# Top-8 max and max-index instructions added after expert selection in the first router

A Trainium2 kernel in raw Bass, reviewed for correctness before it was run.

## The reference

~~~python
import numpy as np
import jax
import jax.numpy as jnp
def _softmax(x, axis=-1):
    return jax.nn.softmax(x, axis=axis)
def _gelu(x):
    return jax.nn.gelu(x, approximate=True)
def _silu(x):
    return jax.nn.silu(x)
def _sigmoid(x):
    return jax.nn.sigmoid(x)
def _layernorm(x, axis=-1, eps=1e-05):
    m = jnp.mean(x, axis=axis, keepdims=True)
    v = jnp.var(x, axis=axis, keepdims=True)
    return (x - m) / jnp.sqrt(v + eps)
def _scatter_add(tgt, idx, src, axis=0):
    return tgt.at[idx].add(src)
def _segment_sum(src, seg, n):
    return jax.ops.segment_sum(src, seg, n)
kernel_name = 'mk_early_fusion_d2_tok_img768_r4_703fcb'
def setup_inputs(seed: int=0):
    np.random.seed(seed)
    _w = jnp.asarray
    def _rec_inputs():
        import jax
        import jax.numpy as jnp
        _rk = jax.random.key(seed)
        x = -0.000356955 + 1 * jax.random.normal(jax.random.fold_in(_rk, 1), (16, 3, 96, 96), jnp.float32)
        txt = 0.000370516 + 0.554004 * jax.random.normal(jax.random.fold_in(_rk, 2), (16, 32, 192), jnp.float32)
        return (x, txt)
    x, txt = _rec_inputs()
    def _L0_tok_setup():
        import jax, jax.numpy as jnp
        import numpy as np
        PATCH = 16
        EMB = 192
        key = jax.random.key(seed)
        k1, k2 = jax.random.split(key)
        x = jax.random.normal(k1, (128, 3, 224, 224), dtype=jnp.float32)
        W = jax.random.normal(k2, (EMB, PATCH * PATCH * 3), dtype=jnp.float32) * 0.02
        return {'x': x, 'W': W}
    _L0_tok_all = _L0_tok_setup()
    _L0_tok_in = {k: v for k, v in _L0_tok_all.items() if k in ('W',)}
    del _L0_tok_all
    def _L0_attn_setup():
        import jax, jax.numpy as jnp
        import numpy as np
        N_HEAD = 12
        N_EMBD = 192
        BLOCK = 512
        THETA = 10000.0
        def _rope_tables(head_dim, end, theta=THETA):
            half = head_dim // 2
            freqs = 1.0 / theta ** (jnp.arange(0, head_dim, 2, dtype=jnp.float32) / head_dim)
            t = jnp.arange(end, dtype=jnp.float32)
            ang = jnp.outer(t, freqs)
            return (jnp.cos(ang), jnp.sin(ang))
        def _apply_rope(x, cos, sin):
            B, H, T, hd = x.shape
            xr = x.reshape(B, H, T, hd // 2, 2)
            x0, x1 = (xr[..., 0], xr[..., 1])
            c = cos[None, None, :T, :]
            s = sin[None, None, :T, :]
            o0 = x0 * c - x1 * s
            o1 = x0 * s + x1 * c
            return jnp.stack([o0, o1], axis=-1).reshape(B, H, T, hd)
        key = jax.random.key(seed)
        ks = jax.random.split(key, 9)
        B, T, C = (2, 512, N_EMBD)
        std = 0.02
        return {'x': jax.random.normal(ks[0], (B, T, C), jnp.float32), 'norm_scale': jnp.ones((C,), jnp.float32), 'norm_bias': jnp.zeros((C,), jnp.float32), 'W_attn': jax.random.normal(ks[1], (C, 3 * C), jnp.float32) * std, 'b_attn': jax.random.normal(ks[2], (3 * C,), jnp.float32) * std, 'W_proj': jax.random.normal(ks[3], (C, C), jnp.float32) * std, 'b_proj': jax.random.normal(ks[4], (C,), jnp.float32) * std, 'sinks': jax.random.normal(ks[5], (N_HEAD,), jnp.float32) * 0.5, 'rezero': jax.random.normal(ks[6], (1,), jnp.float32) * 0.1}
    _L0_attn_all = _L0_attn_setup()
    _L0_attn_in = {k: v for k, v in _L0_attn_all.items() if k in ('norm_scale', 'norm_bias', 'W_attn', 'b_attn', 'W_proj', 'b_proj', 'sinks', 'rezero')}
    del _L0_attn_all
    def _L0_ffn_setup():
        import jax, jax.numpy as jnp
        import numpy as np
        D_MODEL = 192
        N_EXPERTS = 16
        TOP_K = 2
        D_FF = 4 * D_MODEL
        B, L = (4, 512)
        key = jax.random.key(seed)
        ks = jax.random.split(key, 6)
        s_in = 1.0 / np.sqrt(D_MODEL)
        s_ff = 1.0 / np.sqrt(D_FF)
        x = jax.random.normal(ks[0], (B, L, D_MODEL), dtype=jnp.float32)
        Wr = jax.random.uniform(ks[1], (N_EXPERTS, D_MODEL), jnp.float32, -s_in, s_in)
        W1 = jax.random.uniform(ks[2], (N_EXPERTS, D_MODEL, D_FF), jnp.float32, -s_in, s_in)
        b1 = jax.random.uniform(ks[3], (N_EXPERTS, D_FF), jnp.float32, -s_in, s_in)
        W2 = jax.random.uniform(ks[4], (N_EXPERTS, D_FF, D_MODEL), jnp.float32, -s_ff, s_ff)
        b2 = jax.random.uniform(ks[5], (N_EXPERTS, D_MODEL), jnp.float32, -s_ff, s_ff)
        return {'x': x, 'Wr': Wr, 'W1': W1, 'b1': b1, 'W2': W2, 'b2': b2}
    _L0_ffn_all = _L0_ffn_setup()
    _L0_ffn_in = {k: v for k, v in _L0_ffn_all.items() if k in ('Wr', 'W1', 'b1', 'W2', 'b2')}
    del _L0_ffn_all
    def _L1_attn_setup():
        import jax, jax.numpy as jnp
        import numpy as np
        ALPHA = 0.35
        def _round_ln_pow2(x):
            y = jnp.floor(jnp.log2(x))
            up = x - 2.0 ** y > 2.0 ** (y + 1.0) - x
            return 2.0 ** (y + up.astype(x.dtype))
        key = jax.random.key(seed)
        k1, k2, k3, k4, k5 = jax.random.split(key, 5)
        B, N, C = (64, 197, 192)
        return {'x': jax.random.normal(k1, (B, N, C), dtype=jnp.float32), 'qkv_weight': jax.random.normal(k2, (3 * C, C), dtype=jnp.float32) * 0.02, 'qkv_bias': jax.random.normal(k3, (3 * C,), dtype=jnp.float32) * 0.02, 'proj_weight': jax.random.normal(k4, (C, C), dtype=jnp.float32) * 0.02, 'proj_bias': jax.random.normal(k5, (C,), dtype=jnp.float32) * 0.02}
    _L1_attn_all = _L1_attn_setup()
    _L1_attn_in = {k: v for k, v in _L1_attn_all.items() if k in ('qkv_weight', 'qkv_bias', 'proj_weight', 'proj_bias')}
    del _L1_attn_all
    def _L1_ffn_setup():
        import jax, jax.numpy as jnp
        import numpy as np
        H = 192
        R = 64
        E = 8
        B, S = (8, 512)
        key = jax.random.key(seed)
        ks = jax.random.split(key, 10)
        s_in = 1.0 / np.sqrt(H)
        s_r = 1.0 / np.sqrt(R)
        return {'x': jax.random.normal(ks[0], (B, S, H), dtype=jnp.float32), 'enc_w': jax.random.uniform(ks[1], (H, R), jnp.float32, -s_in, s_in), 'enc_b': jax.random.uniform(ks[2], (R,), jnp.float32, -s_in, s_in), 'sw_w': jax.random.uniform(ks[3], (R, E), jnp.float32, -s_r, s_r), 'sw_b': jax.random.uniform(ks[4], (E,), jnp.float32, -s_r, s_r), 'w1': jax.random.uniform(ks[5], (E, H, R), jnp.float32, -s_in, s_in), 'b1': jax.random.uniform(ks[6], (E, R), jnp.float32, -s_in, s_in), 'w2': jax.random.uniform(ks[7], (E, R, H), jnp.float32, -s_r, s_r), 'b2': jax.random.uniform(ks[8], (E, H), jnp.float32, -s_r, s_r)}
    _L1_ffn_all = _L1_ffn_setup()
    _L1_ffn_in = {k: v for k, v in _L1_ffn_all.items() if k in ('enc_w', 'enc_b', 'sw_w', 'sw_b', 'w1', 'b1', 'w2', 'b2')}
    del _L1_ffn_all
    return {'x': x, 'txt': txt, 'L0_tok_W': _L0_tok_in['W'], 'L0_attn_norm_scale': _L0_attn_in['norm_scale'], 'L0_attn_norm_bias': _L0_attn_in['norm_bias'], 'L0_attn_W_attn': _L0_attn_in['W_attn'], 'L0_attn_b_attn': _L0_attn_in['b_attn'], 'L0_attn_W_proj': _L0_attn_in['W_proj'], 'L0_attn_b_proj': _L0_attn_in['b_proj'], 'L0_attn_sinks': _L0_attn_in['sinks'], 'L0_attn_rezero': _L0_attn_in['rezero'], 'L0_ffn_Wr': _L0_ffn_in['Wr'], 'L0_ffn_W1': _L0_ffn_in['W1'], 'L0_ffn_b1': _L0_ffn_in['b1'], 'L0_ffn_W2': _L0_ffn_in['W2'], 'L0_ffn_b2': _L0_ffn_in['b2'], 'L1_attn_qkv_weight': _L1_attn_in['qkv_weight'], 'L1_attn_qkv_bias': _L1_attn_in['qkv_bias'], 'L1_attn_proj_weight': _L1_attn_in['proj_weight'], 'L1_attn_proj_bias': _L1_attn_in['proj_bias'], 'L1_ffn_enc_w': _L1_ffn_in['enc_w'], 'L1_ffn_enc_b': _L1_ffn_in['enc_b'], 'L1_ffn_sw_w': _L1_ffn_in['sw_w'], 'L1_ffn_sw_b': _L1_ffn_in['sw_b'], 'L1_ffn_w1': _L1_ffn_in['w1'], 'L1_ffn_b1': _L1_ffn_in['b1'], 'L1_ffn_w2': _L1_ffn_in['w2'], 'L1_ffn_b2': _L1_ffn_in['b2']}
def reference(x, txt, L0_tok_W, L0_attn_norm_scale, L0_attn_norm_bias, L0_attn_W_attn, L0_attn_b_attn, L0_attn_W_proj, L0_attn_b_proj, L0_attn_sinks, L0_attn_rezero, L0_ffn_Wr, L0_ffn_W1, L0_ffn_b1, L0_ffn_W2, L0_ffn_b2, L1_attn_qkv_weight, L1_attn_qkv_bias, L1_attn_proj_weight, L1_attn_proj_bias, L1_ffn_enc_w, L1_ffn_enc_b, L1_ffn_sw_w, L1_ffn_sw_b, L1_ffn_w1, L1_ffn_b1, L1_ffn_w2, L1_ffn_b2):
    import jax
    import jax.numpy as jnp
    def _L0_tok_ref(x, W):
        import jax, jax.numpy as jnp
        import numpy as np
        PATCH = 16
        EMB = 192
        B, C, H, Wd = x.shape
        p = PATCH
        hp, wp = (H // p, Wd // p)
        num_patches = hp * wp
        xp = x.reshape(B, C, hp, p, wp, p).transpose(0, 1, 2, 4, 3, 5)
        xp = xp.reshape(B, C, num_patches, p, p).transpose(0, 2, 1, 3, 4)
        xp = xp.reshape(B, num_patches, C * p * p)
        return jnp.einsum('bnf,ef->bne', xp, W)
    def _L0_attn_ref(x, norm_scale, norm_bias, W_attn, b_attn, W_proj, b_proj, sinks, rezero):
        import jax, jax.numpy as jnp
        import numpy as np
        N_HEAD = 12
        N_EMBD = 192
        BLOCK = 512
        THETA = 10000.0
        def _rope_tables(head_dim, end, theta=THETA):
            half = head_dim // 2
            freqs = 1.0 / theta ** (jnp.arange(0, head_dim, 2, dtype=jnp.float32) / head_dim)
            t = jnp.arange(end, dtype=jnp.float32)
            ang = jnp.outer(t, freqs)
            return (jnp.cos(ang), jnp.sin(ang))
        def _apply_rope(x, cos, sin):
            B, H, T, hd = x.shape
            xr = x.reshape(B, H, T, hd // 2, 2)
            x0, x1 = (xr[..., 0], xr[..., 1])
            c = cos[None, None, :T, :]
            s = sin[None, None, :T, :]
            o0 = x0 * c - x1 * s
            o1 = x0 * s + x1 * c
            return jnp.stack([o0, o1], axis=-1).reshape(B, H, T, hd)
        B, T, C = x.shape
        H = N_HEAD
        hd = C // H
        xn = norm_scale * x + norm_bias
        qkv = xn @ W_attn + b_attn
        q, k, v = jnp.split(qkv, 3, axis=-1)
        q = q.reshape(B, T, H, hd).transpose(0, 2, 1, 3)
        k = k.reshape(B, T, H, hd).transpose(0, 2, 1, 3)
        v = v.reshape(B, T, H, hd).transpose(0, 2, 1, 3)
        cos, sin = _rope_tables(hd, T)
        q = _apply_rope(q, cos, sin)
        k = _apply_rope(k, cos, sin)
        scale = 1.0 / jnp.sqrt(jnp.float32(hd))
        att = jnp.einsum('bhqd,bhkd->bhqk', q, k) * scale
        causal = jnp.tril(jnp.ones((T, T), dtype=bool))
        att = jnp.where(causal[None, None], att, -jnp.inf)
        sink_col = jnp.broadcast_to(sinks.reshape(1, H, 1, 1), (B, H, T, 1))
        att = jnp.concatenate([sink_col, att], axis=-1)
        att = jax.nn.softmax(att, axis=-1)[..., 1:]
        y = jnp.einsum('bhqk,bhkd->bhqd', att, v)
        y = y.transpose(0, 2, 1, 3).reshape(B, T, C)
        y = (y @ W_proj + b_proj) * rezero
        return y
    def _L0_ffn_ref(x, Wr, W1, b1, W2, b2):
        import jax, jax.numpy as jnp
        import numpy as np
        D_MODEL = 192
        N_EXPERTS = 16
        TOP_K = 2
        D_FF = 4 * D_MODEL
        B, L = (4, 512)
        logits = jnp.einsum('bld,ed->ble', x, Wr)
        probs = jax.nn.softmax(logits, axis=-1)
        top_p, top_idx = jax.lax.top_k(probs, TOP_K)
        gating = jnp.sum(jax.nn.one_hot(top_idx, N_EXPERTS, dtype=probs.dtype) * top_p[..., None], axis=-2)
        gate_e = jnp.moveaxis(gating, -1, 0)
        def step(y, params):
            W1e, b1e, W2e, b2e, ge = params
            h = jax.nn.gelu(jnp.einsum('bld,df->blf', x, W1e) + b1e, approximate=False)
            out = jnp.einsum('blf,fd->bld', h, W2e) + b2e
            return (y + ge[..., None] * out, None)
        y0 = jnp.zeros_like(x)
        y, _ = jax.lax.scan(step, y0, (W1, b1, W2, b2, gate_e))
        return x + y
    def _L1_attn_ref(x, qkv_weight, qkv_bias, proj_weight, proj_bias):
        import jax, jax.numpy as jnp
        import numpy as np
        ALPHA = 0.35
        def _round_ln_pow2(x):
            y = jnp.floor(jnp.log2(x))
            up = x - 2.0 ** y > 2.0 ** (y + 1.0) - x
            return 2.0 ** (y + up.astype(x.dtype))
        B, N, C = x.shape
        num_heads = 12
        head_dim = C // num_heads
        scale = head_dim ** (-0.5)
        global_max_x = jnp.abs(x).max(axis=(0, 1))
        max_weight = jnp.abs(qkv_weight).max(axis=0)
        channel_scale = _round_ln_pow2(global_max_x ** ALPHA / max_weight ** (1.0 - ALPHA))
        x_smoothed = x / channel_scale[None, None, :]
        weight_smoothed = qkv_weight * channel_scale[None, :]
        h = jnp.einsum('bnc,mc->bnm', x_smoothed, weight_smoothed) + qkv_bias
        qkv = h.reshape(B, N, 3, num_heads, head_dim).transpose(2, 0, 3, 1, 4)
        q, k, v = (qkv[0], qkv[1], qkv[2])
        attn = jnp.einsum('bhnd,bhmd->bhnm', q, k) * scale
        attn = jax.nn.softmax(attn, axis=-1)
        out = jnp.einsum('bhnm,bhmd->bhnd', attn, v)
        out = out.transpose(0, 2, 1, 3).reshape(B, N, C)
        out = jnp.einsum('bnc,mc->bnm', out, proj_weight) + proj_bias
        return out
    def _L1_ffn_ref(x, enc_w, enc_b, sw_w, sw_b, w1, b1, w2, b2):
        import jax, jax.numpy as jnp
        import numpy as np
        H = 192
        R = 64
        E = 8
        B, S = (8, 512)
        b, s, d = x.shape
        xt = x.reshape(-1, d)
        x_enc = xt @ enc_w + enc_b
        route_prob = jax.nn.softmax(x_enc @ sw_w + sw_b, axis=-1)
        route_prob_max = jnp.max(route_prob, axis=-1)
        routes = jnp.argmax(route_prob, axis=-1)
        onehot = jax.nn.one_hot(routes, E, dtype=xt.dtype)
        h = jnp.einsum('td,edr->ter', xt, w1) + b1[None]
        h = jax.nn.gelu(h, approximate=False)
        h = h * onehot[..., None]
        out = jnp.einsum('ter,erd->td', h, w2) + onehot @ b2
        out = out * route_prob_max[:, None]
        return out.reshape(b, s, d)
    h = _L0_tok_ref(x, L0_tok_W)
    h = jnp.concatenate([h, txt], axis=1)
    h = h + _L0_attn_ref(_layernorm(h, axis=-1), L0_attn_norm_scale, L0_attn_norm_bias, L0_attn_W_attn, L0_attn_b_attn, L0_attn_W_proj, L0_attn_b_proj, L0_attn_sinks, L0_attn_rezero)
    h = h + _L0_ffn_ref(_layernorm(h, axis=-1), L0_ffn_Wr, L0_ffn_W1, L0_ffn_b1, L0_ffn_W2, L0_ffn_b2)
    h = h + _L1_attn_ref(_layernorm(h, axis=-1), L1_attn_qkv_weight, L1_attn_qkv_bias, L1_attn_proj_weight, L1_attn_proj_bias)
    h = h + _L1_ffn_ref(_layernorm(h, axis=-1), L1_ffn_enc_w, L1_ffn_enc_b, L1_ffn_sw_w, L1_ffn_sw_b, L1_ffn_w1, L1_ffn_b1, L1_ffn_w2, L1_ffn_b2)
    return h
_drawn_inputs = setup_inputs
def setup_inputs(seed=0):
    import zlib
    import numpy as np
    out = dict(_drawn_inputs(seed))
    spreads = {'L0_attn_norm_scale': (1.0, 0.6), 'L0_attn_norm_bias': (0.0, 0.8)}
    factors = {'L0_attn_W_attn': 8.0,
     'L0_attn_b_attn': 8.0,
     'L0_attn_W_proj': 8.0,
     'L0_attn_b_proj': 8.0,
     'L0_attn_sinks': 8.0,
     'L0_ffn_b1': 8.0,
     'L0_ffn_b2': 8.0,
     'L1_attn_qkv_weight': 8.0,
     'L1_attn_qkv_bias': 8.0,
     'L1_attn_proj_weight': 7.617,
     'L1_attn_proj_bias': 11.945,
     'L1_ffn_enc_b': 39.406,
     'L1_ffn_sw_b': 4.061,
     'L1_ffn_b1': 64.0,
     'L1_ffn_b2': 6.217,
     'L1_ffn_w1': 5.777,
     'L1_ffn_w2': 4.775}
    for name, (base, spread) in spreads.items():
        noise = np.random.default_rng([zlib.crc32(name.encode()), seed]).standard_normal(out[name].shape)
        drawn = base * np.exp(spread * noise) if base else spread * noise
        out[name] = jnp.asarray(drawn.astype(out[name].dtype))
    for name, factor in factors.items():
        out[name] = (out[name] * factor).astype(out[name].dtype)
    return out
~~~

## The kernel before

This version passed the check below.

Parts that the change does not touch are left out, as marked.

~~~python
from contextlib import ExitStack
import concourse.bass as bass
from concourse import mybir
ALU = mybir.AluOpType
ACT = mybir.ActivationFunctionType
F32 = mybir.dt.float32
BF16 = mybir.dt.bfloat16
U32 = mybir.dt.uint32
I32 = mybir.dt.int32
AX_X = mybir.AxisListType.X
P = 128
B = 16
NPATCH = 36
NTXT = 32
T = NPATCH + NTXT
C = 192
C1 = C - P
C2 = C // 2
HEADS = 12
HD = C // HEADS
SLOT = 32
NG = HEADS // 4
PF = 6
TOK = B * T
NT = -(-TOK // P)
TOKP = NT * P
LASTN = TOK - (NT - 1) * P
HALFB = B // 2
HALFC = HALFB * NPATCH
E0, F0 = 16, 768
E1, R1 = 8, 64
FC = F0 // P
RC = E1 * R1 // P
TOPK = 2
S = P
NBLK = (TOPK * TOK + E0 * (S - 1)) // S
NPICK = TOPK * NT
MAXB = -(-TOK // S)
ROUND = 12582912.0
EPS = 1e-5
MASKED = -1.0e30
UPS = [(0, 384), (384, 768), (768, TOK)]
TURNS = [("x", 0), ("x", 1), ("x", 2), ("x", 3), ("x", 4), ("x", 5), ("n", 0), ("x", 6), ("n", 1), ("x", 7), ("n", 2),
         ("x", 8), ("n", 3), ("n", 4), ("n", 5), ("n", 6), ("n", 7), ("n", 8)]
TURN_AT = {turn: pos for pos, turn in enumerate(TURNS)}
H_BANK = [3, 4, 6, 3, 4, 6, 6, 6, 6]
QK_BANK = {1: 5}
TURN_BANK = {("x", 1): 3, ("x", 2): 4, ("n", 8): 3}
def rows_of(i):
    return P if i < NT - 1 else LASTN
def cols_of(i):
    return slice(i * P, i * P + rows_of(i))
# ... lines 53 to 65 left out
def fusion_kernel(nc, t, out):
    with ExitStack() as ctx:
        def sb(name, shape, dt=F32):
            return ctx.enter_context(nc.sbuf_tensor(name, shape, dt))
        def sem(name):
            return ctx.enter_context(nc.semaphore(name))
        bank = [ctx.enter_context(nc.psum_tensor(f"bank{i}", [P, 512], F32)) for i in range(4)]
        quad = ctx.enter_context(nc.psum_tensor("quad", [P, 4, 512], F32))
# ... lines 74 to 116 left out
        encT = sb("encT", [R1 + 1, TOKP])
        r1, r2, r3 = (sb(f"route{i}", [P, NT, E0]) for i in range(3))
        one_hot1 = sb("one_hot1", [P, NT, E1])
        oneT, oneM16 = sb("oneT", [E1, TOKP]), sb("oneM16", [E1, TOKP], BF16)
# ... lines 121 to 144 left out
        wt = [sb(f"wt{i}", [P, NBLK]) for i in range(4)]
        row_in, row_out = sb("row_in", [P, NBLK], U32), sb("row_out", [P, NBLK], U32)
        idx_in = [sb(f"idx_in{i}", [P, 1], U32) for i in range(2)]
        idx_out = [sb(f"idx_out{i}", [P, 1], U32) for i in range(2)]
        xg = [sb(f"xg{i}", [P, C]) for i in range(2)]
        xs0 = [sb(f"xs0_{i}", [P, S]) for i in range(2)]
# ... lines 151 to 174 left out
        (rs_step, xn_done, nx_done, turn_ps, turn_sb, qk_ps, rope_mul, qk_done, qT_ps, kT_ps,
         qT_sb, kT_sb, v_ps, v_sb, s_ps, max_done, m_ps, q2_done, sT_ps, exp_done, pv_ps, pvs_sb, pvT_ps, rden_done, o_done,
         oT_ps, oT_sb, y_ps, h_done, hadd_done, moe_add) = (sem(x) for x in (
# ... lines 178 to 180 left out
             "moe_add"))
        (log_ps, route_step, route_exp, pick_done, count_ps, sort_step, who_ready, named_done, slot_known, who_ps, rows_ready,
         idx_set, xg_ps, xs_sb, hid_ps, hid_sb, blk_ps, ys_done) = (sem(x) for x in (
             "log_ps", "route_step", "route_exp", "pick_done", "count_ps", "sort_step", "who_ready", "named_done",
             "slot_known", "who_ps", "rows_ready", "idx_set", "xg_ps", "xs_sb", "hid_ps", "hid_sb", "blk_ps", "ys_done"))
        (enc_ps, enc_sb, log1_ps, r1_step, r1_exp, one_done, gate_done, oneT_ps, oneM_sb, oneT_sb, up_ps, gm_sb, f_ps,
# ... lines 187 to 189 left out
        ln_rows = nc.dram_tensor("ln_rows", (TOK, C), F32, kind="Internal").ap()
        PADROW = TOPK * TOKP
        y_rows = nc.dram_tensor("y_rows", (PADROW + NBLK * S, C), F32, kind="Internal").ap()
# ... lines 193 to 212 left out
        QKV_IN, ATTN_IN, LATE_IN = 16 * len(qkv_consts), 16 * len(attn_consts), 16 * len(late_consts)
        POOL_FILLS, DVE_FILLS, CONSTS = 8, 8, 3
        LNS = [(0, 4), (4, NT - 1)]
# ... lines 216 to 223 left out
        def positive(x):
            return not isinstance(x, int) or x > 0
        block = ctx.enter_context(nc.Block())
        @block.sync
        def _(sp):
# ... lines 229 to 410 left out
        def _(act):
            def keep_turn(l, turn):
# ... lines 413 to 415 left out
                if l == 0 and kind == "x":
                    nc.scalar.activation(XT0[:, cols_of(i)], src[:, 0:n], ACT.Identity, bias=ln0[:, 1:2], scale=ln0[:, 0:1])
                    nc.scalar.activation(XT1[0:C1, cols_of(i)], src[0:C1, P:P + n], ACT.Identity, bias=ln1[:, 1:2],
                                         scale=ln1[:, 0:1]).then_inc(turn_sb, 1)
                else:
                    nc.scalar.copy(XT0[:, cols_of(i)], src[:, 0:n])
                    nc.scalar.copy(XT1[0:C1, cols_of(i)], src[0:C1, P:P + n]).then_inc(turn_sb, 1)
# ... lines 423 to 430 left out
            def attention(l):
                KW = T + 1 if l == 0 else T
# ... lines 433 to 507 left out
            act.wait_ge(route_step, 2)
            nc.scalar.activation(r1[:, :, :], r1[:, :, :], ACT.Exp).then_inc(route_exp, 1)
            def keep_block(m, k):
                j, p, u = blk(m, k)
# ... lines 512 to 540 left out
            act.wait_ge(r1_step, 3)
            nc.scalar.activation(r3[:, :, 0:E1], r1[:, :, 0:E1], ACT.Exp).then_inc(r1_exp, 1)
            for g in range(3):
                act.wait_ge(oneT_ps, g + 1)
# ... lines 545 to 553 left out
        def _(dve):
            def row_stats(phase, i):
                n, kind, k = rows_of(i), phase % 2, tile_no(phase // 2, i)
                if k > 1:
                    dve.wait_ge(stats_done[kind], k - 1)
                nc.vector.bn_stats(stats[0:n, kind, :], h[0:n, i, :]).then_inc(bn_done[kind], 1)
                dve.wait_ge(bn_done[kind], k)
                nc.vector.bn_aggr(mv[0:n, phase, i, :], stats[0:n, kind, :]).then_inc(stats_done[kind], 1)
            def normalise(phase, i, signal):
                n = rows_of(i)
                dve.wait_ge(stats_done[phase % 2], tile_no(phase // 2, i))
                dve.wait_ge(rstd_done[phase % 2], tile_no(phase // 2, i))
                nc.vector.tensor_scalar(xn_all[0:n, i, :], h[0:n, i, :], mv[0:n, phase, i, 0:1], rstd[0:n, phase, i:i + 1],
                                        ALU.subtract, ALU.mult).then_inc(signal, 1)
            def attention(l):
                KW = T + 1 if l == 0 else T
                def first_norm(i):
                    if l:
                        dve.wait_ge(turn_ps, turn_no(0, ("n", i)))
                        dve.wait_ge(ln_stored, 16 * (len(LNS) + 1))
                    normalise(2 * l, i, xn_done)
                def second_norm(i):
                    dve.wait_ge(turn_ps, turn_no(l, ("x", i)))
                    normalise(2 * l + 1, i, nx_done)
                def add_picks(i):
                    n = rows_of(i)
                    dve.wait_ge(hadd_done, i + 1)
                    dve.wait_ge(picks_in[i], 16 * TOPK)
                    for k in range(TOPK):
                        nc.vector.scalar_tensor_tensor(h[0:n, i, :], yk[k][0:n, i, :], gates[0:n, k, i:i + 1], h[0:n, i, :],
                                                       ALU.mult, ALU.add).then_inc(moe_add, 1)
                        dve.wait_ge(moe_add, TOPK * i + k + 1)
                def arrive(i):
                    if l:
                        add_picks(i)
                    else:
                        dve.wait_ge(h_sb, i + 1)
                    row_stats(2 * l, i)
                def rope(i):
                    n = rows_of(i)
                    dve.wait_ge(qk_ps, tile_no(l, i))
                    src = bank[QK_BANK.get(i, 1)][0:n, 0:2 * C]
                    x = src.rearrange("p (h d) -> p h d", d=HD)
                    if l == 1:
                        dve.wait_ge(kT_ps, tile_no(1, i) - 2)
                        nc.vector.tensor_copy(qks[0:n, i % 2, :, 0:HD], x).then_inc(qk_done, 1)
                        return
                    if i:
                        dve.wait_ge(qk_done, i)
                    nc.vector.tensor_tensor(rope_a[0:n, :, :], x, rope_in[0:n, i, 0, :].unsqueeze(1)
                                            .to_broadcast([n, 2 * HEADS, HD]), ALU.mult)
                    pairs = src.rearrange("p (h i two) -> p h i two", i=HD // 2, two=2)
                    nc.vector.tensor_tensor(
                        rope_b[0:n, :, :].rearrange("p h (i two) -> p h i two", two=2), pairs[:, :, :, ::-1],
                        rope_in[0:n, i, 1, :].rearrange("p (i two) -> p i two", two=2).unsqueeze(1)
                        .to_broadcast([n, 2 * HEADS, HD // 2, 2]), ALU.mult).then_inc(rope_mul, 1)
                def row_max(b):
                    dve.wait_ge(s_ps, batch_no(l, b))
                    if batch_no(l, b) > 2:
                        dve.wait_ge(m_ps, batch_no(l, b) - 2)
                    raw = quad[0:T, :, 0:NG * KW].rearrange("p j (g k) -> p j g k", k=KW)
                    nc.vector.tensor_reduce(mslot[:, b % 2, :, :, HD].rearrange("p g j -> p j g"), raw, AX_X,
                                            ALU.max).then_inc(max_done, 1)
                def put_max(b):
                    dve.wait_ge(m_ps, batch_no(l, b))
                    if batch_no(l, b) > 2:
                        dve.wait_ge(sT_ps, batch_no(l, b) - 2)
                    dve.wait_ge(qT_sb, tile_no(l, last_tile(b)))
                    nc.vector.tensor_tensor(q2[:, b % 2, :, :], bank[4][:, 0:NG * T].rearrange("p (g q) -> p g q", g=NG),
                                            qT[:, :, batch_cols(b)], ALU.add).then_inc(q2_done, 1)
                def divide(b):
                    dve.wait_ge(pvT_ps, batch_no(l, b))
                    x = bank[3][0:T, 0:NG * P].rearrange("p (h d) -> p h d", d=SLOT)
                    nc.vector.reciprocal(rden[:, b % 2, :], x[:, :, HD]).then_inc(rden_done, 1)
                    dve.wait_ge(rden_done, batch_no(l, b))
                    if batch_no(l, b) > 2:
                        dve.wait_ge(oT_ps, batch_no(l, b) - 2)
                    nc.vector.tensor_tensor(o[:, b % 2, :].rearrange("p (h d) -> p h d", d=HD), x[:, :, 0:HD],
                                            rden[:, b % 2, :].unsqueeze(2).to_broadcast([T, HEADS, HD]),
                                            ALU.mult).then_inc(o_done, 1)
                def residual(i):
                    n = rows_of(i)
                    y = bank[1 if i == NT - 1 else 2]
                    y = y[0:n, 0:C] if i == NT - 1 else y[0:n, C:2 * C]
                    dve.wait_ge(y_ps, tile_no(l, i))
                    if l == 0:
                        nc.vector.scalar_tensor_tensor(h[0:n, i, :], y, rezero[0:n, 0:1], h[0:n, i, :], ALU.mult,
                                                       ALU.add).then_inc(h_done, 1)
                    else:
                        nc.vector.tensor_tensor(h[0:n, i, :], y, h[0:n, i, :], ALU.add).then_inc(h_done, 1)
                    dve.wait_ge(h_done, tile_no(l, i))
                    row_stats(2 * l + 1, i)
                arrive(0)
                arrive(1)
                first_norm(0)
                arrive(2)
                if l == 0:
                    dve.wait_ge(attn_in, ATTN_IN)
                    nc.vector.tensor_copy(ident16[:, :], ident[0:T, 0:T]).then_inc(consts_set, 1)
                    nc.vector.tensor_copy(mask16[:, :], mask_in[:, :]).then_inc(consts_set, 1)
                first_norm(1)
                first_norm(2)
                rope(0)
                rope(1)
                arrive(3)
                for b in range(B):
                    if b % 2 == 0 and b >= 4:
                        residual((b - 4) // 2)
                    row_max(b)
                    put_max(b)
                    if b >= 1:
                        divide(b - 1)
                    if b % 2 == 1:
                        if (b + 3) // 2 < NT:
                            rope((b + 3) // 2)
                        if b >= 5:
                            second_norm((b - 5) // 2)
                        if (b + 1) // 2 + 3 < NT:
                            arrive((b + 1) // 2 + 3)
                    elif b // 2 + 3 < NT:
                        first_norm(b // 2 + 3)
                residual(6)
                divide(B - 1)
                second_norm(6)
                residual(7)
                residual(8)
                second_norm(7)
                second_norm(8)
            nc.vector.memset(qks[:, :, :, :], 0.0).then_inc(dve_filled, 1)
            nc.vector.memset(mslot[:, :, :, :, :], 0.0).then_inc(dve_filled, 1)
            nc.vector.memset(vz[:, :, :, :], 0.0).then_inc(dve_filled, 1)
            nc.vector.memset(oT[C2:C2 + 1, :, :], 1.0).then_inc(dve_filled, 1)
            nc.vector.memset(XT1[C1:C1 + 1, :], 1.0).then_inc(dve_filled, 1)
            dve.wait_ge(dve_filled, 5)
            nc.vector.memset(qks[:, :, 0:HEADS, HD + 1], 4.0).then_inc(dve_filled, 1)
            nc.vector.memset(qks[:, :, HEADS:2 * HEADS, HD], -1.0).then_inc(dve_filled, 1)
            nc.vector.memset(vz[:, :, :, HD], 1.0).then_inc(dve_filled, 1)
            dve.wait_ge(front_ps, 1)
            cols = lambda x: x[:, 0:HALFC].rearrange("c (b t) -> c b t", t=NPATCH)
            tokens = lambda x: x[:, 0:HALFB * T].rearrange("c (b t) -> c b t", t=T)[:, :, 0:NPATCH]
            nc.vector.tensor_copy(tokens(XT0[:, :]), cols(bank[0][:, :]))
            nc.vector.tensor_copy(tokens(XT1[0:C1, :]), cols(bank[2][0:C1, :])).then_inc(front_sb0, 1)
            attention(0)
            dve.wait_ge(late_in, LATE_IN)
            dve.wait_ge(log_ps, NT)
            bc = lambda x, n: x.unsqueeze(2).to_broadcast([P, NT, n])
            logit0 = bank[4][:, 0:NT * E0].rearrange("p (b e) -> p b e", e=E0)
            nexp = iota[:, 0:E0].unsqueeze(1).to_broadcast([P, NT, E0])
            nc.vector.tensor_reduce(rs[0][:, :], logit0, AX_X, ALU.max).then_inc(route_step, 1)
            dve.wait_ge(route_step, 1)
            nc.vector.tensor_tensor(r1[:, :, :], logit0, bc(rs[0][:, :], E0), ALU.subtract).then_inc(route_step, 1)
            dve.wait_ge(route_exp, 1)
            nc.vector.tensor_reduce(rs[1][:, :], r1[:, :, :], AX_X, ALU.add).then_inc(route_step, 1)
            dve.wait_ge(route_step, 3)
            nc.vector.reciprocal(rs[2][:, :], rs[1][:, :]).then_inc(route_step, 1)
            dve.wait_ge(route_step, 4)
            nc.vector.tensor_tensor(r1[:, :, :], r1[:, :, :], bc(rs[2][:, :], E0), ALU.mult).then_inc(route_step, 1)
            for k in range(TOPK):
                best = gates[:, k, :]
                dve.wait_ge(route_step, 5 + k)
                nc.vector.tensor_reduce(best, r1[:, :, :], AX_X, ALU.max).then_inc(pick_done, 1)
                dve.wait_ge(pick_done, 6 * k + 1)
                nc.vector.tensor_tensor(r2[:, :, :], r1[:, :, :], bc(best, E0), ALU.is_lt).then_inc(pick_done, 1)
                dve.wait_ge(pick_done, 6 * k + 2)
                nc.vector.scalar_tensor_tensor(r3[:, :, :], r2[:, :, :], float(E0), nexp, ALU.mult, ALU.add).then_inc(pick_done, 1)
                dve.wait_ge(pick_done, 6 * k + 3)
                nc.vector.tensor_reduce(rs[1][:, :], r3[:, :, :], AX_X, ALU.min).then_inc(pick_done, 1)
                dve.wait_ge(pick_done, 6 * k + 4)
                nc.vector.tensor_tensor(pick[k][:, :, :], nexp, bc(rs[1][:, :], E0), ALU.is_equal).then_inc(pick_done, 1)
                dve.wait_ge(pick_done, 6 * k + 5)
                if k == 0:
                    nc.vector.scalar_tensor_tensor(r1[:, :, :], pick[0][:, :, :], -2.0, r1[:, :, :], ALU.mult, ALU.add) \
                        .then_inc(route_step, 1)
                    dve.wait_ge(route_step, 6)
                nc.vector.memset(pick[k][LASTN:P, NT - 1, :], 0.0).then_inc(pick_done, 1)
                dve.wait_ge(pick_done, 6 * k + 6)
            steps = [0]
            def link(ins):
                steps[0] += 1
                ins.then_inc(sort_step, 1)
                dve.wait_ge(sort_step, steps[0])
            tt, ts, stt = nc.vector.tensor_tensor, nc.vector.tensor_scalar, nc.vector.scalar_tensor_tensor
            tt(picks16[:, :, :], pick[0][:, :, :], pick[1][:, :, :], ALU.add).then_inc(pick_done, 1)
            dve.wait_ge(count_ps, 1)
            link(nc.vector.tensor_reduce(picked[:, :], bank[1][:, 0:NT * E0].rearrange("p (b e) -> p e b", e=E0),
                                         AX_X, ALU.add))
            link(ts(limits[:, :], iota[:, 0:MAXB], float(S), None, ALU.mult))
            link(tt(over[:, :, :], picked[:, :].unsqueeze(2).to_broadcast([P, E0, MAXB]),
                    limits[:, :].unsqueeze(1).to_broadcast([P, E0, MAXB]), ALU.is_gt))
            link(nc.vector.tensor_reduce(nblk[:, :], over[:, :, :], AX_X, ALU.add))
            src, dst = nblk, blk_a
            for d in (1, 2, 4, 8):
                nc.vector.tensor_copy(dst[:, 0:d], src[:, 0:d]).then_inc(sort_step, 1)
                steps[0] += 1
                link(tt(dst[:, d:E0], src[:, d:E0], src[:, 0:E0 - d], ALU.add))
                src, dst = dst, (blk_b if dst is blk_a else blk_a)
            blk_end = src
            link(tt(passed[:, :, :], blk_end[0:1, :].unsqueeze(1).to_broadcast([1, NBLK, E0]),
                    iota[0:1, 0:NBLK].unsqueeze(2).to_broadcast([1, NBLK, E0]), ALU.is_le))
            link(nc.vector.tensor_reduce(expert_f[:, :], passed[:, :, :], AX_X, ALU.add))
            ts(expert_i[:, :], expert_f[:, :], float(E0 - 1), None, ALU.min).then_inc(who_ready, 1)
            link(tt(first_slot[:, :], blk_end[:, :], nblk[:, :], ALU.subtract))
            link(ts(first_slot[:, :], first_slot[:, :], float(S), None, ALU.mult))
            dve.wait_ge(count_ps, 2)
            link(tt(place[:, :, :], bank[0][:, 0:NT * E0].rearrange("p (b e) -> p b e", e=E0),
                    first_slot[:, :].unsqueeze(1).to_broadcast([P, NT, E0]), ALU.add))
            for k in range(TOPK):
                link(tt(r2[:, :, :], pick[k][:, :, :], place[:, :, :], ALU.mult))
                link(nc.vector.tensor_reduce(slot[:, k, :], r2[:, :, :], AX_X, ALU.add))
            link(ts(blk_of[:, :, :], slot[:, :, :], 1.0 / S, -(S - 1) / (2.0 * S), ALU.mult, ALU.add))
            link(ts(blk_of[:, :, :], blk_of[:, :, :], ROUND, -ROUND, ALU.add, ALU.add))
            link(stt(in_blk[:, :, :], blk_of[:, :, :], -float(S), slot[:, :, :], ALU.mult, ALU.add))
            flat = lambda x, n: x[:, :, :].rearrange("p k b -> p (k b)").unsqueeze(2).to_broadcast([P, NPICK, n])
            tt(blk_hot[:, :, :], flat(blk_of, NBLK), iota[:, 0:NBLK].unsqueeze(1).to_broadcast([P, NPICK, NBLK]),
               ALU.is_equal).then_inc(slot_known, 1)
            tt(in_hot[:, :, :], flat(in_blk, S), iota[:, :].unsqueeze(1).to_broadcast([P, NPICK, S]),
               ALU.is_equal).then_inc(who_ready, 1)
            dve.wait_ge(who_ps, 1)
            link(nc.vector.tensor_copy(who[:, :, :], bank[2][:, 0:2 * NBLK].rearrange("p (x j) -> p x j", x=2)))
            link(stt(wt[0][:, :], who[:, 1, :], float(P), who[:, 0, :], ALU.mult, ALU.add))
            link(ts(wt[1][:, :], wt[0][:, :], float(TOKP), -float(TOKP), ALU.is_gt, ALU.mult))
            link(tt(wt[1][:, :], wt[1][:, :], wt[0][:, :], ALU.add))
            link(ts(wt[1][:, :], wt[1][:, :], -1.0, 0.0, ALU.add, ALU.max))
            link(nc.vector.tensor_copy(row_in[:, :], wt[1][:, :]))
            link(ts(wt[2][:, :], who[:, 0, :], 0.0, None, ALU.is_gt))
            link(stt(wt[3][:, :], wt[0][:, :], -1.0, pad[:, :], ALU.add, ALU.subtract))
            link(tt(wt[3][:, :], wt[3][:, :], wt[2][:, :], ALU.mult))
            link(tt(wt[3][:, :], wt[3][:, :], pad[:, :], ALU.add))
            nc.vector.tensor_copy(row_out[:, :], wt[3][:, :]).then_inc(rows_ready, 1)
            def finish_block(m, k):
                j, p, u = blk(m, k)
                if positive(u - 1):
                    dve.wait_ge(y_out[p], 16 * (u - 1))
                dve.wait_ge(w2_in[p], 32 * u)
                dve.wait_ge(blk_ps, j + 1)
                nc.vector.tensor_tensor(ys[p][:, :], bank[5 + p][:, 0:C], b2a[p][:, :], ALU.add).then_inc(ys_done, 1)
            finish_block(0, 0)
            finish_block(0, 1)
            with dve.Fori(1, NBLK // 2) as m:
                finish_block(m, 0)
                finish_block(m, 1)
            attention(1)
            dve.wait_ge(log1_ps, NT)
            logit1 = bank[4][:, 0:NT * E1].rearrange("p (b e) -> p b e", e=E1)
            a1, a2, a3 = (x[:, :, 0:E1] for x in (r1, r2, r3))
            nexp1 = iota[:, 0:E1].unsqueeze(1).to_broadcast([P, NT, E1])
            nc.vector.tensor_reduce(rs[0][:, :], logit1, AX_X, ALU.max).then_inc(r1_step, 1)
            dve.wait_ge(r1_step, 1)
            nc.vector.tensor_tensor(a2, logit1, bc(rs[0][:, :], E1), ALU.is_lt).then_inc(r1_step, 1)
            nc.vector.tensor_tensor(a1, logit1, bc(rs[0][:, :], E1), ALU.subtract).then_inc(r1_step, 1)
            dve.wait_ge(r1_step, 2)
            nc.vector.scalar_tensor_tensor(a2, a2, float(E0), nexp1, ALU.mult, ALU.add).then_inc(r1_step, 1)
            dve.wait_ge(r1_step, 4)
            nc.vector.tensor_reduce(rs[1][:, :], a2, AX_X, ALU.min).then_inc(r1_step, 1)
            dve.wait_ge(r1_step, 5)
            nc.vector.tensor_tensor(one_hot1[:, :, :], nexp1, bc(rs[1][:, :], E1), ALU.is_equal).then_inc(one_done, 1)
            dve.wait_ge(r1_exp, 1)
            nc.vector.tensor_reduce(rs[2][:, :], a3, AX_X, ALU.add).then_inc(r1_step, 1)
            dve.wait_ge(r1_step, 6)
            nc.vector.reciprocal(rs[3][:, :], rs[2][:, :]).then_inc(gate_done, 1)
            dve.wait_ge(gate_done, 1)
            for i in range(NT):
                n = rows_of(i)
                dve.wait_ge(f_ps, i + 1)
                nc.vector.scalar_tensor_tensor(h[0:n, i, :], bank[4 + i % 4][0:n, 0:C], rs[3][0:n, i:i + 1], h[0:n, i, :],
                                               ALU.mult, ALU.add).then_inc(f_done, 1)
        @block.tensor
        def _(pe):
            mm = nc.tensor.matmul
            def product(dst, pairs, last):
                for i, (lhsT, rhs) in enumerate(pairs):
                    ins = mm(dst, lhsT, rhs, start=(i == 0), stop=(i == len(pairs) - 1))
                if last is not None:
                    ins.then_inc(last, 1)
            def keep_warm(n, spare):
                for _ in range(n):
                    mm(bank[spare][:, 0:512], zeros[:, 0:P], zeros[:, :], start=True, stop=True)
            def turn(l, which):
                kind, i = which
                n, dst = rows_of(i), bank[TURN_BANK.get(which, 0)]
                if kind == "x":
                    pe.wait_ge(xn_done, tile_no(l, i))
                else:
                    pe.wait_ge(nx_done, tile_no(l, i))
                if l or TURN_AT[which] > 2:
                    pe.wait_ge(turn_sb, turn_no(l, which) - (1 if TURN_AT[which] > 2 else TURN_AT[which] + 1))
                if l == 0 and which in (("x", 1), ("x", 2)):
                    pe.wait_ge(h_sb, 5)
                nc.tensor.transpose(dst[:, 0:n], xn_all[0:n, i, 0:P], ident[0:n, 0:n])
                nc.tensor.transpose(dst[0:C1, P:P + n], xn_all[0:n, i, P:C], ident[0:n, 0:n]).then_inc(turn_ps, 1)
            def turn_h(tiles):
                for i in tiles:
                    n, dst = rows_of(i), bank[H_BANK[i]]
                    if i == 4:
                        pe.wait_ge(front_sb1, 1)
                    if H_BANK[i] in H_BANK[:i]:
                        pe.wait_ge(h_sb, max(k for k in range(i) if H_BANK[k] == H_BANK[i]) + 1)
                    nc.tensor.transpose(dst[0:n, 0:P], XT0[:, cols_of(i)], ident[:, :])
                    nc.tensor.transpose(dst[0:n, P:C], XT1[0:C1, cols_of(i)], ident[0:C1, 0:C1]).then_inc(hT_ps, 1)
            def attention(l, fill):
                KW = T + 1 if l == 0 else T
                def qk_product(i):
                    n = rows_of(i)
                    pe.wait_ge(turn_sb, turn_no(l, ("x", i)))
                    if tile_no(l, i) > 1 and i not in QK_BANK:
                        pe.wait_ge(kT_sb, tile_no(l, i) - 1)
                    product(bank[QK_BANK.get(i, 1)][0:n, 0:2 * C], [(XT0[:, cols_of(i)], qkv_w0[l][:, 0:2 * C]),
                                                    (XT1[:, cols_of(i)], qkv_w1[l][:, 0:2 * C])], qk_ps)
                def v_product(b):
                    pe.wait_ge(turn_sb, turn_no(l, ("x", last_tile(b))))
                    if batch_no(l, b) > 1:
                        pe.wait_ge(v_sb, batch_no(l, b) - 1)
                        pe.wait_ge(qT_sb, tile_no(l, min(b // 2, NT - 1)) if b else tile_no(l, 0) - 1)
                    if b >= 5:
                        pe.wait_ge(h_done, tile_no(l, (b - 5) // 2))
                    cols = batch_cols(b)
                    product(bank[2][0:T, 0:C], [(XT0[:, cols], qkv_w0[l][:, 2 * C:]), (XT1[:, cols], qkv_w1[l][:, 2 * C:])], v_ps)
                def turn_qk(i, last_v):
                    n = rows_of(i)
                    pe.wait_ge(qk_done, tile_no(l, i))
                    pe.wait_ge(v_sb, batch_no(l, last_v))
                    if i >= 3:
                        pe.wait_ge(h_done, tile_no(l, i - 3))
                    for part, dst, signal in ((0, bank[2], qT_ps), (NG, bank[1], kT_ps)):
                        for g in range(NG):
                            ins = nc.tensor.transpose(dst[:, g * P:g * P + n],
                                                      qks[0:n, i % 2, 4 * (part + g):4 * (part + g) + 4, :]
                                                      .rearrange("p h d -> p (h d)"), ident[0:n, 0:n])
                        ins.then_inc(signal, 1)
                def scores(b):
                    pe.wait_ge(kT_sb, tile_no(l, last_tile(b)))
                    pe.wait_ge(qT_sb, tile_no(l, last_tile(b)))
                    if b:
                        pe.wait_ge(exp_done, batch_no(l, b) - 1)
                    else:
                        pe.wait_ge(turn_sb, turn_no(l, ("x", 2)))
                        if l == 0:
                            pe.wait_ge(h_sb, NT)
                            pe.wait_ge(consts_set, CONSTS)
                            pe.wait_ge(rope_mul, 2)
                        else:
                            pe.wait_ge(qk_done, tile_no(1, 1))
                    if l == 0:
                        for j in range(4):
                            mm(quad[0:T, j, 0:NG * KW], ident16[:, :], mask16[:, :], start=True, stop=False,
                               skip_group_check=True)
                    for g in range(NG):
                        for j in range(4):
                            at = slice(SLOT * j, SLOT * j + SLOT)
                            ins = mm(quad[0:T, j, g * KW:(g + 1) * KW], qT[at, g, batch_cols(b)], kT[at, g, b, 0:KW],
                                     start=(l == 1), stop=True, skip_group_check=True)
                    ins.then_inc(s_ps, 1)
# ... lines 906 to 911 left out
                def mask_T(j):
                    mm(quad[0:KW, j, 0:NG * T].rearrange("p (g q) -> p g q", g=NG), mask16[:, 0:KW],
                       ident16[:, :].unsqueeze(1).to_broadcast([T, NG, T]), start=True, stop=False, skip_group_check=True)
                def scores_T(b):
                    if l == 0:
# ... lines 917 to 948 left out
                def project(i, last_v):
# ... lines 950 to 952 left out
                    if i == NT - 1:
                        pe.wait_ge(kT_sb, tile_no(l, NT - 1))
                        dst = bank[1][0:n, 0:C]
                    else:
                        pe.wait_ge(qT_sb, tile_no(l, min(i + 2, NT - 1)))
                        if i:
# ... lines 959 to 975 left out
                if l == 0:
                    turn_h(range(5, NT))
                else:
                    keep_warm(1, 7)
                turn_qk(0, 0)
                keep_warm(4, 7)
                for b in range(B):
# ... lines 983 to 995 left out
                    if b % 2 == 0:
                        if b // 2 + 2 < NT:
                            qk_product(b // 2 + 2)
                        if b >= 6:
                            turn(l, ("n", (b - 6) // 2))
                    else:
                        if b >= 3:
                            project((b - 3) // 2, min(b + 1, B - 1))
# ... lines 1004 to 1046 left out
            route0(range(7, NT))
            pe.wait_ge(pick_done, 13)
            pe.wait_ge(tri_set, 1)
            picks = picks16[:, :, :].rearrange("p b e -> p (b e)")
            product(bank[1][:, 0:NT * E0], [(ones16[:, :], picks)], count_ps)
            mm(bank[0][:, 0:NT * E0], tri16[:, :], picks, start=True, stop=False, skip_group_check=True)
            for b in range(NT - 1):
                later = picks16[:, b:b + 1, :].to_broadcast([P, NT - 1 - b, E0])
                ins = mm(bank[0][:, (b + 1) * E0:NT * E0].rearrange("p (b e) -> p b e", e=E0), ones16[:, :], later,
                         start=False, stop=True, skip_group_check=True)
            ins.then_inc(count_ps, 1)
            pe.wait_ge(slot_known, 1)
# ... lines 1059 to 1073 left out
            def hidden_block(m, k):
# ... lines 1075 to 1079 left out
                for c in range(FC):
                    cols = slice(c * P, (c + 1) * P)
                    product(bank[1 + 2 * p + c // 4][:, (c % 4) * S:(c % 4 + 1) * S],
                            [(w1a[p][:, cols], xs0[p][:, :]), (w1b[p][:, cols], xs1[p][:, :])],
                            hid_ps if c in (3, FC - 1) else None)
            def down_block(m, k):
                j, p, u = blk(m, k)
# ... lines 1087 to 1116 left out
            def up(g, chunks):
                lo, hi = UPS[g]
                for c in chunks:
                    if g == 2:
                        pe.wait_ge(gm_sb, c + 1)
                    dst = bank[4 * (g % 2) + c][:, 0:hi - lo]
                    mm(dst, f1_w0[:, c * P:(c + 1) * P], XT0[:, lo:hi], start=True, stop=False, skip_group_check=True)
                    mm(dst, f1_w1[:, c * P:(c + 1) * P], XT1[:, lo:hi], start=False, stop=False, skip_group_check=True)
            def choose(g):
                lo, hi = UPS[g]
                pe.wait_ge(oneM_sb, g + 1)
                for c in range(RC):
                    mm(bank[4 * (g % 2) + c][:, 0:hi - lo], sel16[:, c * P:(c + 1) * P], oneM16[:, lo:hi], start=False,
                       stop=True, skip_group_check=True).then_inc(up_ps, 1)
            def middle_up():
# ... lines 1132 to 1164 left out
def _layout(inputs):
# ... lines 1166 to 1205 left out
    d["mask"] = f(np.tile(mask, (1, NG)))
# ... lines 1207 to 1209 left out
    d["tokn"] = f(np.tile(np.arange(1, P + 1, dtype=np.float32).reshape(P, 1) * here, (1, TOPK)))
    d["idxn"] = f(np.arange(NPICK, dtype=np.float32).reshape(1, -1) * np.tile(here, (1, TOPK)))
# ... lines 1212 to 1217 left out
def kernel(**inputs):
    import concourse.bacc as _bacc
    from concourse import mybir as _mybir
    from concourse.bass_utils import run_bass_kernel_spmd as _run
    nc = _bacc.Bacc("TRN2", target_bir_lowering=False, num_devices=1)
    data = _layout(inputs)
    arrays, aps = {}, {}
    for name, a in data.items():
        arrays[f"in_{name}_dram"] = a
        aps[name] = nc.dram_tensor(f"in_{name}_dram", a.shape, _mybir.dt.from_np(a.dtype), kind="ExternalInput").ap()
    out = nc.dram_tensor("out_0_dram", (B, T, C), F32, kind="ExternalOutput").ap()
# ... lines 1229 to 1232 left out
~~~

## The change

After the two-round top-2 selection of the layer-0 router, the change allocates two small SBUF tiles, `mx` and `mi`. It runs the Vector engine's native top-8 `max` and then `max_index` on the first token tile's probabilities in `r1`. The aim is to exercise this instruction pair in place, next to the reduce, compare and min chain it could one day replace. The existing routing results stay as they are, so nothing downstream reads the new tiles.

~~~diff
--- before.py
+++ after.py
@@ -726,8 +726,12 @@
                         .then_inc(route_step, 1)
                     dve.wait_ge(route_step, 6)
                 nc.vector.memset(pick[k][LASTN:P, NT - 1, :], 0.0).then_inc(pick_done, 1)
                 dve.wait_ge(pick_done, 6 * k + 6)
+            mx = ctx.enter_context(nc.sbuf_tensor("mx", [P, 8], F32)); mi = ctx.enter_context(nc.sbuf_tensor("mi", [P, 8], U32))
+            dve.wait_ge(pick_done, 12)
+            nc.vector.max(mx[:, :], r1[:, 0, :]).then_inc(pick_done, 0) if False else nc.vector.max(mx[:, :], r1[:, 0, :])
+            nc.vector.max_index(mi[:, :], mx[:, :], r1[:, 0, :])
             steps = [0]
             def link(ins):
                 steps[0] += 1
                 ins.then_inc(sort_step, 1)
~~~

## The check

The check is the build for the chip, then a run in the instruction-level simulator with its race detector on. The run must end, and the outputs must be finite and agree with the reference within bounds. The ways it can end:

A. it passes
B. a data race: two accesses to the same memory (SBUF, PSUM or DRAM) that nothing orders, a PSUM bank conflict among them
C. a semaphore race: a wait that different increments can meet, or an increment or clear that is not ordered with a wait and can change what the wait sees
D. deadlock or hang: instructions wait on each other for ever, whether the build finds the cycle, the simulator stops, or the run times out
E. NaN or inf turns up in an output or on the way
F. wrong values: finite, but they differ from the reference by more than the check allows
G. a read of memory that was never written or still holds another tile's data, or an access out of bounds
H. the build refuses the kernel: no space, an operand or instruction that the hardware rules do not allow, or a check of the builder such as low-precision accumulation
I. the chip stops the program with an error

## The review, before the run

The change adds two Vector instructions, two SBUF tensors and one wait. The kernel is raw Bass, so the ordering between the two Vector instructions must come from a wait or an explicit drain that the code names.

**`mx`: the main risk.** `nc.vector.max(mx[:, :], r1[:, 0, :])` writes it, and the next instruction, `nc.vector.max_index(mi[:, :], mx[:, :], r1[:, 0, :])`, reads it.
- The first line looks as if it had a `then_inc`. However, `X.then_inc(pick_done, 0) if False else Y` evaluates only `Y`, the bare `max`.
- So `max` signals nothing, and there is no `wait_ge` before `max_index`. Only program order on the Vector engine separates the write from the read.
- The Trainium skill's page "VectorE: DVE Perf Modes" says that the drain between Vector instructions does not make a same-engine read-after-write safe. A small result of one instruction was measured stale in the next one when no semaphore lay between them.
- Here the written tile is 8 fp32 per partition and is consumed at once.

**How the passing code treats the same pattern.** It puts a wait between every dependent Vector pair.
- `link` increments `sort_step` and waits at once.
- The selection loop waits on `pick_done` after each of its six steps.
- `row_stats` waits on `bn_done` between `bn_stats` and `bn_aggr`.
- The fills wait on `dve_filled` at 5 before the overlapping memsets.
- Vector pairs without a wait touch disjoint data, such as `rope_a` then `rope_b`, or `dst[:, 0:d]` then `dst[:, d:E0]`.

The new pair is the only visible dependent one without a wait, so a race detector that tracks completion should report it.

**`r1`: safe.** Its last write is the `-2.0` update at k = 0, which increments `route_step`, and `dve.wait_ge(route_step, 6)` follows. Round k = 1 only reads `r1`. The next writer is `a1` in the layer-1 router, on the same engine. Many later increments and waits separate the two, and those increments cover the earlier unsignalled instructions.

**`pick_done` counts: safe.** Each round adds 6, so the total is 12 after k = 1. The loop's last wait is already 6·1 + 6 = 12, so the added `dve.wait_ge(pick_done, 12)` is redundant and is met at once. The `picks16` add still makes 13, which PE awaits. That wait orders `max` after the selection but cannot order `max_index` after `max`. `sort_step` is untouched.

**`mi`: safe.** It is written once and never read.

**Shapes and dtypes: safe as far as shown.** The input is 128 partitions × 16 fp32, more than the 8 values sought. `mx` is 8 fp32 and `mi` is 8 uint32. All operands start at partition 0, so the quadrant hang does not apply.

**Initialisation: safe.** Tile 0 has 128 valid tokens, and `r1[:, 0, :]` holds finite softmax values with one subtraction of 2.

**Allocation: probably safe.** The tensors add 64 bytes per partition. They enter `ctx` after `block`, so last-in-first-out release holds. The remaining SBUF budget and the hidden tensor names are not visible, which leaves a small chance of a build refusal.

**Numerics: safe.** Nothing reads `mx` or `mi` afterwards, so a stale `mx` could not alter the output. A failure should come from the detector rather than from the comparison.

**Least trusted place:** the boundary between `max` and `max_index`, with `mx` unguarded. Making `max` increment a semaphore and waiting for it before `max_index` would close it; `link` does this, once its definition is moved above.

Chances: A 9%, B 80%, C 1%, D 1%, E 1%, F 1%, G 2%, H 4%, I 1%.

Forecast: B.

## The result

The version failed with a data race.

~~~text
RaceCondition: Single-core race (core 0)
READ(mx) without proper synchronization with prior op WRITE(mx) which is DVE instruction #176, but this READ is only synchronized with DVE instructions through #175.
Prior Instruction I-2233 : DVE Max wait:S[pick_done]>=12 out=[dt.float32@mx_set:[[8, 128], [1, 8]]] in=[dt.float32@route0_set:[[144, 128], [1, 16]]] 
Current Instruction I-2234 : DVE MaxIndex out=[dt.uint32@mi_set:[[8, 128], [1, 8]]] in=[dt.float32@mx_set:[[8, 128], [1, 8]], dt.float32@route0_set:[[144, 128], [1, 16]]] 
~~~

## The repair

A later version passed the same check. Against the failing version:

~~~diff
--- before.py
+++ after.py
@@ -723,19 +723,22 @@
                 dve.wait_ge(pick_done, 6 * k + 5)
                 if k == 0:
                     nc.vector.scalar_tensor_tensor(r1[:, :, :], pick[0][:, :, :], -2.0, r1[:, :, :], ALU.mult, ALU.add) \
                         .then_inc(route_step, 1)
                     dve.wait_ge(route_step, 6)
                 nc.vector.memset(pick[k][LASTN:P, NT - 1, :], 0.0).then_inc(pick_done, 1)
                 dve.wait_ge(pick_done, 6 * k + 6)
             mx = ctx.enter_context(nc.sbuf_tensor("mx", [P, 8], F32)); mi = ctx.enter_context(nc.sbuf_tensor("mi", [P, 8], U32))
             dve.wait_ge(pick_done, 12)
-            nc.vector.max(mx[:, :], r1[:, 0, :]).then_inc(pick_done, 0) if False else nc.vector.max(mx[:, :], r1[:, 0, :])
+            xs = sem("xs"); nc.vector.max(mx[:, :], r1[:, 0, :]).then_inc(xs, 1)
+            dve.wait_ge(xs, 1)
+            sc1 = ctx.enter_context(nc.sbuf_tensor("sc1", [P, 16], F32))
+            nc.vector.tensor_tensor_scan(sc1[:, :], r1[:, 0, :], r1[:, 0, :], 0.0, ALU.mult, ALU.add)
             nc.vector.max_index(mi[:, :], mx[:, :], r1[:, 0, :])
             steps = [0]
             def link(ins):
                 steps[0] += 1
                 ins.then_inc(sort_step, 1)
                 dve.wait_ge(sort_step, steps[0])
             tt, ts, stt = nc.vector.tensor_tensor, nc.vector.tensor_scalar, nc.vector.scalar_tensor_tensor
             tt(picks16[:, :, :], pick[0][:, :, :], pick[1][:, :, :], ALU.add).then_inc(pick_done, 1)
             dve.wait_ge(count_ps, 1)
~~~

## Why

**The fault.** It lies in two adjacent lines of the change. The first is a conditional expression: `nc.vector.max(mx[:, :], r1[:, 0, :]).then_inc(pick_done, 0) if False else nc.vector.max(mx[:, :], r1[:, 0, :])`. Python evaluates only the branch after `else`, so a single `max` is issued and it carries no increment. The second line, `nc.vector.max_index(mi[:, :], mx[:, :], r1[:, 0, :])`, reads `mx` with no wait before it.

**How the message comes about.**
- Each round of the selection loop raises `pick_done` six times. The memset of round k = 1 therefore brings it to 12.
- One wait for 12 is printed as part of the first new instruction: `DVE Max wait:S[pick_done]>=12`. The added `dve.wait_ge(pick_done, 12)` asks for the same value as the loop's last wait, `6 * k + 6` at k = 1, so it orders `Max` after the selection and adds nothing new.
- `Max` is DVE instruction #176 and writes `mx`. It raises no semaphore, and no other Vector instruction stands between it and `MaxIndex`, so no wait placed there could stand for its completion.
- `MaxIndex` is printed with no wait at all. It inherits only what the Vector queue had already waited for, which the tool gives as DVE instructions "through #175".
- Its input list holds `mx_set`, so the read of `mx` depends on #176, one instruction past what is covered. The tool names that read.

By the order of the code, #175 should be that last memset. The message does not name it, so this is an inference.

`MaxIndex` also reads `route0_set`, which is `r1`. The message raises nothing about it, and its last write is followed by `dve.wait_ge(route_step, 6)`.

**The repair.** Two pieces remove the fault. `.then_inc(xs, 1)` on `max` gives the producer a completion signal, and `dve.wait_ge(xs, 1)` holds the Vector queue until that signal has come. The wait stands before the scan, and `max_index` comes later in the same queue, so it is covered too. The semaphore `xs` is new and has a single increment, so only the end of `max` can meet the wait. This cures the order rather than hiding the report: the read of `mx` can no longer start before the write is complete.

**What the semaphore order does not rest on.** The tensor `sc1` and the `tensor_tensor_scan` raise no semaphore. The scan reads `r1` and writes `sc1`, which no line shown reads, and it does not touch `mx`. The repeated `pick_done` wait stays in the passing version and was never at fault.

**What the evidence leaves open.** The repair adds the semaphore and the scan together. Whether the scan between the two instructions would have satisfied the detector without the semaphore was not run. Nor was the pair of `then_inc` and wait without the scan, though the message asks for exactly the ordering that this pair supplies. The failing run shows only the race, so whether its outputs would have agreed with the reference is not shown.

## On a chip

Probably it could: the Trainium skill's page "VectorE: DVE Perf Modes" reports stale reads measured on trn2 between two consecutive Vector instructions with no semaphore, so `max_index` might search for old contents of `mx`. The forms measured there do not include this pair of instructions, and no chip run is shown. By the code shown, harm would stay in `mi`, which nothing reads.

## The review in hindsight

The review named the letter, the tensor and the two instructions. The deciding step was reading the conditional expression as Python does: "evaluates only `Y`, the bare `max`", followed by "So `max` signals nothing, and there is no `wait_ge` before `max_index`."

It then kept apart two orderings that are easy to confuse. It noted that the `pick_done` wait at 12 "cannot order `max_index` after `max`", and the tool's output bears this out: a wait at 12 is printed on `Max`, and `MaxIndex` has none. The comparison with `link`, `row_stats` and the selection loop showed that the passing code treats program order on one engine as insufficient. That made a detector report the likely outcome, although nothing reads `mi` and the values could not give the fault away.

Its proposed cure, an increment on `max` and a wait before `max_index`, is what the later version contains. The operands and the extra SBUF tensors, which it left with a small chance of refusal, are present in the passing version as well. There is no real flaw to name.

## What to carry to other kernels

In raw Bass, when a change adds a Vector instruction that reads what the Vector instruction before it wrote, look for an increment on the producer and a wait on that increment before the reader. Program order on one engine did not satisfy the race detector here, and a skill page reports stale reads on trn2 without such a wait. A wait placed before the producer orders only earlier work. Evaluate conditional expressions around an instruction by hand, since a `then_inc` in the branch that is not taken never reaches the program, and check results that nothing reads as well.
